# A change to a kernel

A Trainium2 kernel in raw Bass. Each change is traced through the code before it is run; then its result is given, and at the end why.

## The inputs

The reference program's inputs, by name, type and shape:

~~~text
x: float32 [8, 56, 128]
ctx_512: float32 [8, 1500, 64]
L0_attn_Wq: float32 [128, 128]
L0_attn_bq: float32 [128]
L0_attn_Wk: float32 [128, 128]
L0_attn_bk: float32 [128]
L0_attn_Wv: float32 [128, 128]
L0_attn_bv: float32 [128]
L0_attn_Wo: float32 [128, 128]
L0_attn_bo: float32 [128]
L0_xattn_ln1_g: float32 [128]
L0_xattn_ln1_b: float32 [128]
L0_xattn_ln2_g: float32 [128]
L0_xattn_ln2_b: float32 [128]
L0_xattn_a1_wq: float32 [16, 128, 32]
L0_xattn_a1_wk: float32 [16, 128, 32]
L0_xattn_a1_wv: float32 [16, 128, 32]
L0_xattn_a1_li1_w: float32 [512, 128]
L0_xattn_a1_li1_b: float32 [128]
L0_xattn_a1_lnx_g: float32 [128]
L0_xattn_a1_lnx_b: float32 [128]
L0_xattn_a1_lny_g: float32 [128]
L0_xattn_a1_lny_b: float32 [128]
L0_xattn_a1_ln3_g: float32 [128]
L0_xattn_a1_ln3_b: float32 [128]
L0_xattn_a1_li2_w: float32 [128, 512]
L0_xattn_a1_li2_b: float32 [512]
L0_xattn_a1_li3_w: float32 [512, 128]
L0_xattn_a1_li3_b: float32 [128]
L0_xattn_a2_wq: float32 [16, 128, 32]
L0_xattn_a2_wk: float32 [16, 64, 32]
L0_xattn_a2_wv: float32 [16, 64, 32]
L0_xattn_a2_li1_w: float32 [512, 128]
L0_xattn_a2_li1_b: float32 [128]
L0_xattn_a2_lnx_g: float32 [128]
L0_xattn_a2_lnx_b: float32 [128]
L0_xattn_a2_lny_g: float32 [64]
L0_xattn_a2_lny_b: float32 [64]
L0_xattn_a2_ln3_g: float32 [128]
L0_xattn_a2_ln3_b: float32 [128]
L0_xattn_a2_li2_w: float32 [128, 512]
L0_xattn_a2_li2_b: float32 [512]
L0_xattn_a2_li3_w: float32 [512, 128]
L0_xattn_a2_li3_b: float32 [128]
L0_ffn_weight: float32 [128, 128]
L0_ffn_bias: float32 [128]
L1_attn_conv_w: float32 [128, 4]
L1_attn_gate_w: float32 [128, 128]
L1_attn_gate_b: float32 [128]
L1_attn_mlp_up_w: float32 [512, 128]
L1_attn_mlp_up_b: float32 [512]
L1_attn_mlp_down_w: float32 [128, 512]
L1_attn_mlp_down_b: float32 [128]
L1_attn_state_in_w: float32 [512, 128]
L1_attn_state_out_w: float32 [128, 512]
L1_attn_state_decay_logit: float32 [4]
L1_attn_read_bits_w: float32 [18, 128]
L1_attn_write_bits_w: float32 [18, 128]
L1_attn_qkey_w: float32 [32, 128]
L1_attn_wkey_w: float32 [32, 128]
L1_attn_value_w: float32 [32, 128]
L1_attn_mem_out_w: float32 [128, 32]
L1_attn_write_gate_w: float32 [1, 128]
L1_attn_write_gate_b: float32 [1]
L1_attn_gate_long_w: float32 [1, 128]
L1_attn_gate_long_b: float32 [1]
L1_attn_gate_mem_w: float32 [1, 128]
L1_attn_gate_mem_b: float32 [1]
L1_xattn_Wq: float32 [128, 128]
L1_xattn_bq: float32 [128]
L1_xattn_Wk: float32 [64, 128]
L1_xattn_bk: float32 [128]
L1_xattn_Wv: float32 [64, 128]
L1_xattn_bv: float32 [128]
L1_xattn_Wo: float32 [128, 128]
L1_xattn_bo: float32 [128]
L1_ffn_gate_weight: float32 [8, 128]
L1_ffn_w_gate: float32 [8, 64, 128]
L1_ffn_w_up: float32 [8, 64, 128]
L1_ffn_w_down: float32 [8, 128, 64]
L1_ffn_ws_gate: float32 [128, 128]
L1_ffn_ws_up: float32 [128, 128]
L1_ffn_ws_down: float32 [128, 128]
~~~

## The kernel

This version passes the check below. Parts that the changes do not touch are left out, as marked.

~~~python
import itertools
from contextlib import ExitStack
import concourse.bass as bass
from concourse import mybir
F32 = mybir.dt.float32
BF16 = mybir.dt.bfloat16
I32 = mybir.dt.int32
ALU = mybir.AluOpType
ACT = mybir.ActivationFunctionType
X_AXIS = mybir.AxisListType.X
XY_AXES = mybir.AxisListType.XY
BATCH, SEQ, DM, CTX, CD = 8, 56, 128, 1500, 64
N = BATCH * SEQ
NP = N + 8
HEADS, TILES = 16, 4
PAIRS = BATCH // 2
CHUNKS, CP = 12, 125
ROWT = HEADS * SEQ // 128
TBLK, TB = 3, 500
HALF = N
# ... lines 21 to 28 left out
class Signal:
# ... lines 30 to 35 left out
    def count(self, product):
        return self.products.index(product) + 1
def build(nc, packs, where, ctx512, out):
    with ExitStack() as ctx:
# ... lines 40 to 57 left out
        def par(name, lo=0, hi=None, rows=128):
            p, at, n = where[name]
            return params[p][0:rows, at + lo:at + (n if hi is None else hi)]
        def col(name, j=0, rows=128):
            return par(name, j, j + 1, rows)
        psum = ctx.enter_context(nc.psum_tensor("psum", [128, 8, 512], F32))
        def bank(b, n=512, rows=128):
            return psum[0:rows, b, 0:n]
        raw = sb("raw", [CP, BATCH * CHUNKS, CD])
        normed = sb("nrm", [128, BATCH * CHUNKS, CD])
# ... lines 68 to 70 left out
        tokmem = sb("tok", [128, TOKENS, CHUNKS * 64])
        token_rows = [tokmem[:, i, :].bitcast(BF16) for i in range(TOKENS)]
        tok = [t[0:CP].rearrange("p (c d) -> p c d", d=128) for t in token_rows]
        highmem = sb("tok_high", [CP, TOKENS, CHUNKS * 65 // 2])
        tok1 = [highmem[:, i, :].bitcast(BF16).rearrange("p (c d) -> p c d", d=65) for i in range(TOKENS)]
        ident16 = sb("ident16", [128, 128], BF16)
# ... lines 77 to 79 left out
        csq = params["first"][0:CP, N:N + 24 * CD].rearrange("p (a b) -> p a b", b=CD)
# ... lines 81 to 97 left out
        def spare(lo, shape, rows=128):
            n = shape[0] * (shape[1] if len(shape) > 1 else 1)
            v = qmem[0:rows, lo:lo + n]
# ... lines 101 to 103 left out
        class Region:
            def __init__(self):
                self.at = 0
            def take(self, shape, dt=F32, rows=128):
# ... lines 108 to 111 left out
                v = scratch[0:rows, self.at:self.at + words]
# ... lines 113 to 121 left out
        R = Region()
        vS = R.take([PAIRS, 1024])
        sc = R.take([2, HEADS * SEQ])
        ex = R.take([2, HEADS * SEQ])
        pr_ = R.take([2, HEADS * 64])
# ... lines 127 to 130 left out
        R = Region()
        CR = {}
        for i in range(2):
            CR["ya", i] = R.take([CHUNKS * 128], BF16)
            CR["yb", i] = R.take([CHUNKS * 128], BF16)
        held = R.at
        for i in range(2):
            CR["qa", i] = R.take([896], BF16)
            CR["qb", i] = R.take([896], BF16)
        CR["p"] = R.take([RING, 896])
        CR["pl"] = R.take([RING, 896], BF16)
        usb = R.take([1024])
        mxp = R.take([ROWT, TBLK])
        nmx = R.take([8], BF16)
        un = kT[:, 0, 0:ROWT * CD].rearrange("p (r d) -> p r d", d=CD)
        rec = R.take([8])
        def p_high(slot):
            return CR["p"][0:CP, slot, :].bitcast(BF16).rearrange("p (n two) -> p n two", two=2)[:, :, 1]
# ... lines 149 to 152 left out
        stored = sem("stored")
        ln_cen, ln_sq, ln_var, ln_log, ln_rstd = (
            [sem(f"ln_{n}{p}") for p in range(2)] for n in ("cen", "sq", "var", "log", "rstd"))
        own_log, own_rstd = sem("own_log"), sem("own_rstd")
# ... lines 157 to 166 stand in the diff
        cx_sum, cx_cen, cx_sq, cx_var, cx_log, cx_rstd = (
            sem("ctx_" + n) for n in ("sum", "cen", "sq", "var", "log", "rstd"))
        def keep_warm(n, b=2, constant=None):
            constant = par("mean").bitcast(BF16) if constant is None else constant
            for _ in range(n):
                nc.tensor.matmul(bank(b, 256), constant[:, 0:128], constant, start=True, stop=True)
        HALVES = (slice(0, N // 2), slice(N // 2, N))
# ... lines 174 to 176 left out
        LEAD = (slice(0, 2 * SEQ), slice(2 * SEQ, N))
# ... lines 178 to 219 left out
        def sq_act(act, k, p, x=None, ready=None):
            cols = parts_of(k)[p]
            if x is None:
# ... lines 223 to 225 left out
            nc.scalar.activation(sq[:, cols], cen(k, p) if x is None else x[:, cols], ACT.Square).then_inc(ln_sq[p], 1)
# ... lines 227 to 272 left out
        def attn0_pe(pe):
# ... lines 274 to 283 left out
            for p in range(PAIRS + 1):
                if p < PAIRS:
# ... lines 286 to 301 left out
                    for h in range(HEADS):
# ... lines 303 to 310 left out
                if p:
# ... lines 312 to 315 left out
                    for h in range(HEADS):
# ... lines 317 to 379 left out
        def context_center(pool, g):
# ... lines 381 to 384 left out
            nc.gpsimd.tensor_tensor(nrm[:, crows(g), :], raw[:, crows(g), :], bc(csum[:, crows(g)], CD),
                                    ALU.subtract).then_inc(cx_cen, 1)
# ... lines 387 to 409 left out
        def self_pe(pe):
# ... lines 411 to 431 left out
            def scores(p):
# ... lines 433 to 537 left out
        def self_pool(pool):
            pool.wait_ge(loaded["third"], 16 * PIECES)
            pool.wait_ge(loaded["second"], 16)
            for p in pairs:
# ... lines 542 to 544 left out
                nc.gpsimd.tensor_tensor(
                    sc[:, p % 2, :].rearrange("p (x t) -> p x t", t=56),
                    ex[:, p % 2, :].rearrange("p (x t) -> p x t", t=56),
                    par("future").unsqueeze(1).to_broadcast([128, 16, 56]), ALU.mult).then_inc(*a1_pool.done(f"m{p}"))
# ... lines 549 to 615 left out
        class Mlp:
# ... lines 617 to 693 left out
            def residual_dve(self, dve, w, p, outer_of=None):
# ... lines 695 to 699 left out
                if outer_of is not None:
# ... lines 701 to 768 left out
        FRONT = [("Q", 0), ("Q", 1)] + [("M", u) for u in range(21)] + [("A", 0), ("A", 1)]
        LAG = 2
        SIDE = (0, 1, 7)
        def placement(front, outputs):
            at = [[] for _ in range(CHUNKS)]
# ... lines 774 to 784 left out
        class Cross:
            def __init__(self, tag, src, wk, wv):
                self.tag, self.src, self.wk, self.wv = tag, src, wk, wv
                (self.aux_ready, self.aux_freed, self.act_freed, self.scores, self.probs, self.pv_done, self.mean_turned, self.tok_high,
                 self.tok_set, self.tok1_set, self.ya_in, self.yb_in, self.q_high, self.max_set, self.rec_set, self.mean_set, self.low_dve,
                 self.low_pool, self.front_act, self.front_dve, self.front_low) = (
                    sem(f"{tag}_{n}") for n in (
                        "aux_ready", "aux_freed", "act_freed", "scores", "probs", "pv", "mean_turned", "tok_high", "tok_set", "tok1_set",
                        "ya_in", "yb_in", "q_high", "max_set", "rec_set", "mean_set", "low_dve", "low_pool",
                        "front_act", "front_dve", "front_low"))
# ... lines 795 to 797 left out
                for b in range(BATCH):
# ... lines 799 to 807 left out
                self.last = [(u, len(self.order) + k, BATCH - 1)
                             for k, u in enumerate([("N", 0), ("O", 0)])]
                self.order += [(u, b) for u, _, b in self.last]
            def plan(self):
                return FRONT, (1, 2, CHUNKS - 1)
            def place(self, b):
                return placement(b < BATCH - 1, b > 0)
            def owner(self, kind, b, c):
                return b - 1 if kind in "NO" else b + 1
            def low_on_pool(self, n):
                if n >= CHUNKS * (BATCH - 1) + 3:
                    return n % 2 == 0
                return n % CHUNKS not in self.low_dve_at
            def slot(self, h):
                return slot_of(h)
            def units_of(self, b, c):
                units = list(itertools.chain(*self.steps[b][c]))
                if c in (1, 2):
                    return [u for u in itertools.chain(*self.steps[b][1]) if u[0] == ("Q", c - 1)]
# ... lines 827 to 829 left out
            def freed(self, idx):
                return sum(u[0] not in "TN" and not self.on_act(u) and (u[0], b) != ("Q", 0) for u, b in self.order[:idx + 1])
            def freed_by_act(self, idx):
                return sum(u[0] != "N" and self.on_act(u) for u, b in self.order[:idx + 1])
            def home(self, idx):
                kind, k = self.order[idx][0]
                if idx >= len(self.front):
                    return SIDE[idx % 3]
                return (5, 0)[k] if kind == "Q" else (4, 5, 0)[(idx - 2) % 3]
            def wait_freed(self, eng, idx):
                u, b = self.order[idx]
                if u[0] == "N":
                    eng.wait_ge(self.mean_turned, 2 * b + 2)
                elif self.on_act(u):
                    eng.wait_ge(self.act_freed, self.freed_by_act(idx))
                else:
                    eng.wait_ge(self.aux_freed, self.freed(idx))
            def index(self, kind, k, b):
                return self.order.index(((kind, k), b))
            def pe_unit(self, pe, u, idx, b):
# ... lines 850 to 852 left out
                if kind == "Q" and k:
# ... lines 854 to 856 left out
                elif idx in (3, 4):
                    pe.wait_ge(self.front_low, idx - 2)
                B, i = self.home(idx), b % 2
                if kind == "Q":
                    if b:
                        self.wait_freed(pe, idx - 2)
                    for n in range(8):
                        for half in range(2):
                            j, r = n // 2, 2 * half + n % 2
                            rows = slice(64 * half, 64 * half + 64)
                            h = 4 * j + r
                            mm = nc.tensor.matmul(psum[0:65, self.home(idx + half), 56 * n:56 * n + 56],
                                                  par(self.wk, 65 * h, 65 * h + 65)[rows, :],
                                                  qT[rows, j, 56 * b:56 * b + 56], start=True, stop=True)
# ... lines 871 to 873 left out
                elif kind == "M":
                    if k == 0:
                        pe.wait_ge(self.ya_in, 16 * (b + 1))
                        if b:
                            pe.wait_ge(self.q_high, 2 * b)
# ... lines 879 to 895 stand in the diff
                        pair = un[:, 2 * q:min(2 * q + 2, ROWT), :].rearrange("p r d -> p (r d)")
                        mm = nc.tensor.transpose(psum[0:64 if q == 3 else 128, B, 128 * q:128 * q + 128], pair,
                                                 par("ident"))
                else:
                    pe.wait_ge(self.mean_turned, 2 * b + 2)
                    for h in range(HEADS):
                        j, r = h // 4, h % 4
                        mm = nc.tensor.matmul(psum[32 * r:32 * r + 32, B, 56 * j:56 * j + 56],
# ... lines 904 to 911 left out
            def pv(self, pe, n, half):
                b, c = n // CHUNKS, n % CHUNKS
                t, t1 = tok[b % TOKENS], tok1[b % TOKENS]
                sums = 6
                if half == 0:
                    pe.wait_ge(self.probs, n + 1)
# ... lines 918 to 922 left out
                    for r in range(ROWT):
                        rows = high[:, 128 * r:128 * r + 128]
                        nc.tensor.matmul(psum[:, sums, 65 * r:65 * r + 65], rows, t1[:, c, :],
                                         start=(c == 0 and r == 0), stop=False, skip_group_check=True)
                        nc.tensor.matmul(psum[:, sums, 65 * r:65 * r + 64], rows, t[:, c, 0:64],
                                         start=False, stop=False, skip_group_check=True)
                else:
                    self.wait_low(pe, n)
                    for r in range(ROWT):
                        mm = nc.tensor.matmul(psum[:, sums, 65 * r:65 * r + 65],
                                              CR["pl"][0:CP, n % RING, 128 * r:128 * r + 128], t1[:, c, :],
                                              start=False, stop=(c == CHUNKS - 1), skip_group_check=True)
# ... lines 935 to 958 stand in the diff
                    b, c = n // CHUNKS, n % CHUNKS
                    lots = list(self.steps[b][c])
                    def sums_of_earlier():
                        for half in range(2):
                            if lots:
                                for unit in lots.pop(0):
                                    self.pe_unit(pe, *unit)
                            if n >= LAG:
                                self.pv(pe, n - LAG, half)
                    if n == 0:
# ... lines 969 to 980 stand in the diff
                        self.pe_unit(pe, *unit)
                for n in range(CHUNKS * BATCH - LAG, CHUNKS * BATCH):
                    for half in range(2):
                        self.pv(pe, n, half)
                if projection is not None:
                    done = self.index("O", 0, BATCH - 2)
                    pe.wait_ge(self.probs, CHUNKS * BATCH)
                    projection(0, [HALVES[0]], self.act_freed, self.freed_by_act(done))
                    projection(1, [slice(N // 2, N - SEQ)], self.act_freed, self.freed_by_act(done))
                if projection is None:
                    pe.wait_ge(self.probs, CHUNKS * BATCH)
# ... lines 992 to 995 left out
                for unit in self.last:
                    keep_warm(4, 2 if projection is None else 4)
                    self.pe_unit(pe, *unit)
                if projection is None:
                    keep_warm(WARM_G, 2)
            def act_unit(self, act, u, idx, b):
                kind, k = u
                B, i = self.home(idx), b % 2
                if kind == "Q":
                    act.wait_ge(self.aux_ready, idx + 1)
                    if k == 0 and b >= 2:
                        self.wait_freed(act, self.index("A", 1, b - 2))
                    cols = slice(HALF * k, HALF * k + HALF)
                    nc.scalar.activation(CR["qa", i][0:64, cols], bank(B, HALF, 64), ACT.Copy)
                    ins = nc.scalar.activation(CR["qa", i][64:128, cols], bank(B, HALF, 64), ACT.Copy)
# ... lines 1011 to 1025 stand in the diff
                    if b:
                        act.wait_ge(self.aux_ready, self.index("O", 0, b - 1) + 1)
                    for odd in range(2):
                        tiles = 4 - odd
                        mine = usb[0:64, :].rearrange("p (q two t) -> p q two t", two=2, t=128)[:, 0:tiles, odd, :]
                        sums = psum[64 * odd:64 * odd + 64, B, 0:128 * tiles].rearrange("p (q t) -> p q t", t=128)
                        if self is cross1:
# ... lines 1033 to 1037 left out
                else:
                    nc.scalar.activation(oT[:, :, 56 * b:56 * b + 56],
                                         psum[:, B, 0:224].rearrange("p (j t) -> p j t", t=56), ACT.Copy
                                         ).then_inc(self.act_freed, 1)
            def front_high_act(self, act):
                act.wait_ge(self.aux_ready, 1)
                nc.scalar.activation(CR["qa", 0][0:64, 0:HALF], bank(self.home(0), HALF, 64), ACT.Copy
                                     ).then_inc(self.front_act, 1)
            def high_act(self, act, b, k):
                lot = slice(6 * k, 6 * k + 6)
                act.wait_ge(self.tok_high, 2 * b + k + 1)
                act.wait_ge(tok_ones, 2 * TOKENS + 1)
                nc.scalar.activation(tok1[b % TOKENS][:, lot, 0:64], tok[b % TOKENS][:, lot, 64:128], ACT.Copy
                                     ).then_inc(self.tok1_set, 1)
            def beside_act(self, act, b, c):
                if c == 7 and 0 < b < BATCH - 1:
# ... lines 1054 to 1059 stand in the diff
                    context_square(act, 3)
                if (b, c) == (0, 9):
                    context_rstd(act, 1)
            second_high = (0, 1)
            def run_act(self, act):
                for n in range(CHUNKS * BATCH):
                    b, c = n // CHUNKS, n % CHUNKS
                    units = self.units_of(b, c)
                    act.wait_ge(self.scores, n + 1)
                    if n >= RING:
                        act.wait_ge(self.pv_done, n - RING + 1)
                    S = 2 + 2 * (n % 2)
                    nc.scalar.activation(CR["p"][0:CP, n % RING, :].rearrange("p (f n) -> p f n", f=2),
                                         psum[0:CP, S:S + 2, 0:HALF], ACT.Exp).then_inc(self.probs, 1)
# ... lines 1074 to 1080 left out
            def low_part(self, eng, ops, n, done):
                eng.wait_ge(self.probs, n + 1)
                if n >= RING:
                    eng.wait_ge(self.pv_done, n - RING + 1)
                ops.tensor_tensor(CR["pl"][0:CP, n % RING, :], CR["p"][0:CP, n % RING, :], p_high(n % RING),
                                  ALU.subtract).then_inc(done, 1)
            def dve_unit(self, dve, u, idx, b):
                kind, k = u
                B, i = self.home(idx), b % 2
# ... lines 1090 to 1097 stand in the diff
                    nc.vector.tensor_reduce(mxp[:, r, t:t + 1], bank(B, TB), X_AXIS, ALU.max).then_inc(self.aux_freed, 1)
                    if k == 20:
                        dve.wait_ge(self.aux_freed, self.freed(idx))
                        nc.vector.tensor_reduce(nmx[:, 0:ROWT], mxp[:, :, :], X_AXIS, ALU.max,
                                                negate=True).then_inc(self.max_set, 1)
            def mean(self, dve, b):
                sums = psum[:, 6, 0:65 * ROWT].rearrange("p (r d) -> p r d", d=65)
                dve.wait_ge(self.pv_done, CHUNKS * (b + 1))
                nc.vector.reciprocal(rec[:, 0:ROWT], sums[:, :, 64]).then_inc(self.rec_set, 1)
                dve.wait_ge(self.rec_set, b + 1)
                if b:
                    dve.wait_ge(self.aux_ready, self.index("N", 0, b - 1) + 1)
                nc.vector.tensor_tensor(un, sums[:, :, 0:64], bc(rec[:, 0:ROWT], 64), ALU.mult).then_inc(self.mean_set, 1)
# ... lines 1111 to 1118 stand in the diff
                                      ).then_inc(self.front_dve, 1)
                dve.wait_ge(self.front_act, 1)
                dve.wait_ge(self.front_dve, 1)
                nc.vector.tensor_copy(CR["qa", 0][64:128, 0:2 * HALF], CR["qa", 0][0:64, 0:2 * HALF]
# ... lines 1123 to 1136 left out
            def run_dve(self, dve, projected=None):
                for n in range(CHUNKS * BATCH):
                    b, c = n // CHUNKS, n % CHUNKS
# ... lines 1140 to 1151 left out
                self.mean(dve, BATCH - 1)
                if projected is not None:
                    projected()
            def scale_tokens(self, pool, b, k):
                at = slice(CHUNKS * b + 6 * k, CHUNKS * b + 6 * k + 6)
                nc.gpsimd.tensor_tensor(nrm[:, at, :], nrm[:, at, :], bc(crstd[:, at], CD), ALU.mult
                                        ).then_inc(tok_scaled, 1)
            def split_tokens(self, pool, b, k):
                i, lot = b % TOKENS, slice(6 * k, 6 * k + 6)
                at = slice(CHUNKS * b + 6 * k, CHUNKS * b + 6 * k + 6)
                src = self.src[:, at, :]
                if self is cross1:
                    self.scale_tokens(pool, b, k)
                    pool.wait_ge(tok_scaled, 2 * b + k + 1)
                nc.gpsimd.tensor_copy(tok[i][:, lot, 64:128], src).then_inc(self.tok_high, 1)
                self.low_tokens(pool, b, k)
            def high_tokens(self, act, b, k):
                at = slice(CHUNKS * b + 6 * k, CHUNKS * b + 6 * k + 6)
                act.wait_ge(self.pv_done, CHUNKS * (b - 2))
                if self is cross1:
                    act.wait_ge(tok_scaled, 2 * b + k + 1)
                nc.scalar.activation(tok[b % TOKENS][:, 6 * k:6 * k + 6, 64:128], self.src[:, at, :], ACT.Copy
                                     ).then_inc(self.tok_high, 1)
            def low_tokens(self, pool, b, k):
                i, lot = b % TOKENS, slice(6 * k, 6 * k + 6)
                pool.wait_ge(self.tok_high, 2 * b + k + 1)
                nc.gpsimd.tensor_tensor(tok[i][:, lot, 0:64], self.src[:, CHUNKS * b + 6 * k:CHUNKS * b + 6 * k + 6, :],
                                        tok[i][:, lot, 64:128], ALU.subtract).then_inc(self.tok_set, 1)
            def run_pool(self, pool):
                for n in range(CHUNKS * BATCH):
                    b, c = n // CHUNKS, n % CHUNKS
                    if self.low_on_pool(n):
                        self.low_part(pool, nc.gpsimd, n, self.low_pool)
# ... lines 1185 to 1196 stand in the diff
                    sp.wait_ge(self.scores, CHUNKS * (b - 1))
# ... lines 1198 to 1204 stand in the diff
            units_last, second_high = (), (2, 3)
            def __init__(self, tag, src, wv):
                super().__init__(tag, src, None, wv)
                self.key_high, self.q_block, self.q_max = (sem(f"{tag}_{n}") for n in ("key_high", "q_block", "q_max"))
# ... lines 1209 to 1211 left out
            def place(self, b):
                at = [[] for _ in range(CHUNKS)]
                if b < BATCH - 1:
# ... lines 1215 to 1217 left out
                    at[11] += [[], [("A", 0)], [("A", 1)]]
                for c, lots in enumerate(at):
# ... lines 1220 to 1225 left out
                    if b < BATCH - 2 and 8 <= c < 11:
# ... lines 1227 to 1232 left out
            def low_on_pool(self, n):
                if n < CHUNKS:
                    return n not in (1, 2)
                return super().low_on_pool(n)
            def tokens_pool(self, pool, b, c):
                if b == 0 and c in (1, 2):
                    self.split_tokens(pool, 2, c - 1)
                if b and c == 5:
                    for k in range(2):
                        self.low_tokens(pool, b + 2, k)
            def keys_grouped(self, b):
                return self.key_in[b % 2], 16 * 12 * (b // 2 + 1)
            def units_of(self, b, c):
                return list(itertools.chain(*self.steps[b][c]))
            def home(self, idx):
                kind, k = self.order[idx][0]
# ... lines 1249 to 1255 stand in the diff
            def plain_queries(self, i):
                return CR["qb", i]
            def keys_high(self, i):
                return CR["yb", i]
            def keys_done(self, b):
                return self.freed(self.index("K", 2, b))
            def pe_unit(self, pe, u, idx, b):
                kind, k = u
                B, i = self.home(idx), b % 2
# ... lines 1265 to 1271 left out
                if kind == "K":
# ... lines 1273 to 1275 left out
                    cols = slice(512 * k, 512 * k + 512)
                    nc.tensor.matmul(bank(B), wk16[:, 0, :], CR["ya", i][:, cols], start=True, stop=False)
                    mm = nc.tensor.matmul(bank(B), wk16[:, 1, :], CR["ya", i][:, cols], start=False, stop=True)
                else:
# ... lines 1280 to 1286 left out
                    mm = nc.tensor.matmul(bank(B, TB), self.plain_queries(i)[:, 128 * r:128 * r + 128],
# ... lines 1288 to 1292 left out
            def maxima_pe(self, pe, beside):
                for k, u in enumerate(self.front[3:]):
                    self.pe_unit(pe, u, k + 3, 0)
                    for step in beside.get(u, ()):
# ... lines 1297 to 1302 stand in the diff
                    pe.wait_ge(self.q_block, b + 1)
                    pe.wait_ge(group_ones, 2)
                for g in range(4):
# ... lines 1306 to 1312 stand in the diff
                    super().act_unit(act, u, idx, b)
                    return
                act.wait_ge(self.aux_ready, idx + 1)
                if k == 0 and b >= 2:
                    act.wait_ge(*self.keys_grouped(b - 2))
                nc.scalar.activation(self.keys_high(b % 2)[:, 512 * k:512 * k + 512], bank(self.home(idx)), ACT.Identity,
# ... lines 1319 to 1327 left out
            def beside_act(self, act, b, c):
                if b and c in (2, 4) and b < BATCH - 2:
                    self.high_tokens(act, b + 2, c // 2 - 1)
                if c in (7, 8) and b < BATCH - 2:
                    self.high_act(act, b + 2, c - 7)
                if 4 <= c < 8 and b < BATCH - 1:
                    self.blocks_act(act, b + 1, (c - 4,))
            def dve_unit(self, dve, u, idx, b):
# ... lines 1336 to 1342 left out
                cols = slice(512 * k, 512 * k + 512)
                nc.vector.scalar_tensor_tensor(key_low[:, cols], bank(self.home(idx)), col("x_bk"),
                                               self.keys_high(b % 2)[:, cols], ALU.add, ALU.subtract
                                               ).then_inc(self.aux_freed, 1)
            def plain_dve(self, dve, b):
                dve.wait_ge(q_high, 1 if b < 2 else 2)
                nc.vector.tensor_tensor(self.plain_queries(b % 2).rearrange("p (h t) -> p h t", h=HEADS),
                                        q_plain[:, 56 * b:56 * b + 56].unsqueeze(1).to_broadcast([128, HEADS, SEQ]),
                                        par("x_heads").bitcast(BF16).rearrange("p (h t) -> p h t", h=HEADS), ALU.mult
# ... lines 1352 to 1363 left out
            def beside_dve(self, dve, b, c):
                if c == 10 and b < BATCH - 2:
                    self.plain_dve(dve, b + 2)
            def turn_tokens(self, sp, b):
                sp.wait_ge(self.tok_set, 2 * b + 2)
                if b >= 2:
                    sp.wait_ge(self.key_high, 3 * (b - 1))
                sp.dma_start_transpose(chunks_of(CR["ya", b % 2]), token_rows[b % TOKENS]
                                       ).then_inc(self.turned[b % 2], 16)
            def group_keys(self, sp, b):
                sp.wait_ge(self.aux_freed, self.keys_done(b))
                if b >= 2:
                    sp.wait_ge(self.scores, CHUNKS * (b - 1))
                for g in range(4):
                    for lot, part in enumerate((self.keys_high(b % 2), key_low, self.keys_high(b % 2))):
                        sp.dma_start(grouped[b % 2][32 * lot:32 * lot + 32, g, :], part[32 * g:32 * g + 32, :]
# ... lines 1380 to 1384 left out
        q2, q3 = (sig(n + "_pe", ["qa0", "qa1"] + [f"qb{j}" for j in range(4)]) for n in ("q2", "q3"))
        q2_act, q3_act = (sig(n + "_act", ["qa"] + [f"qb{j}" for j in range(4)]) for n in ("q2", "q3"))
        mlp1, mlp2, mlp3 = FirstMlp(), Mlp("mlp2", 6), Mlp("mlp3", 10, False)
        cross1 = Cross("cross1", nrm, "a2_wk", "a2_wv")
        cross2 = KeyCross("cross2", raw, "x_wv")
        REST = (3, 1, 7, 3)
        def lead_queries_pe(pe, w, x, ready, s):
            pe.wait_ge(*ready[0])
            for j in range(4):
                mm = nc.tensor.matmul(psum[:, 4, 112 * j:112 * j + 112], par(w, 128 * j, 128 * j + 128), x[:, LEAD[0]],
                                      start=True, stop=True)
                if j % 2:
                    mm.then_inc(*s.done(f"qa{j // 2}"))
        def rest_queries_pe(pe, w, x, ready, s, done, j):
# ... lines 1399 to 1402 left out
            nc.tensor.matmul(bank(REST[j], width(LEAD[1])), par(w, 128 * j, 128 * j + 128), x[:, LEAD[1]],
                             start=True, stop=True).then_inc(*s.done(f"qb{j}"))
        def lead_queries_act(act, scale, s, done):
            act.wait_ge(s.sem, s.count("qa1"))
            nc.scalar.activation(qT[:, 0:4, LEAD[0]], bank(4, 448).rearrange("p (j t) -> p j t", t=112),
                                 ACT.Copy, scale=scale).then_inc(*done.done("qa"))
        def rest_queries_act(act, scale, s, done):
            for j in range(4):
                act.wait_ge(s.sem, s.count(f"qb{j}"))
                nc.scalar.activation(qT[:, j, LEAD[1]], bank(REST[j], width(LEAD[1])), ACT.Identity,
                                     bias=0.0, scale=scale).then_inc(*done.done(f"qb{j}"))
# ... lines 1414 to 1423 left out
        def rest_plain_pe(pe, x, ready, j):
            if j == 0:
                pe.wait_ge(*ready[1])
                pe.wait_ge(q3_act.sem, q3_act.count("qa"))
# ... lines 1428 to 1430 left out
            nc.tensor.matmul(bank(REST[j], width(LEAD[1])), par("x_wq", 128 * j, 128 * j + 128), x[:, LEAD[1]],
                             start=True, stop=True).then_inc(*q3.done(f"qb{j}"))
# ... lines 1433 to 1436 left out
        def grouped_act(act, p):
            for g in range(4):
                act.wait_ge(q3.sem, q3.count(f"qb{g}" if p else "qa1"))
                src = bank(REST[g], width(LEAD[1])) if p else psum[:, 3, 112 * g:112 * g + 112]
                ins = nc.scalar.activation(qT[:, g, LEAD[p]], src, ACT.Identity, bias=bqs[:, g:g + 1], scale=Q_SCALE)
                if p and g < 3:
                    ins.then_inc(*q3_act.done(f"qb{g}"))
# ... lines 1444 to 1447 left out
            nc.scalar.activation(q_split[0:96, :, LEAD[p]], qT[0:96, 0:4, LEAD[p]], ACT.Copy
                                 ).then_inc(*q3_act.done("qb3" if p else "qa"))
        def low_queries_pool(pool, p):
            pool.wait_ge(q3_act.sem, q3_act.count("qb3" if p else "qa"))
            nc.gpsimd.tensor_tensor(q_split[64:96, :, LEAD[p]], qT[64:96, 0:4, LEAD[p]], q_split[64:96, :, LEAD[p]],
                                    ALU.subtract).then_inc(q_low, 1)
            pool.wait_ge(q_low, p + 1)
        def key_weights_pool(pool):
            pool.wait_ge(loaded["fifth"], 16 * PIECES)
            nc.gpsimd.memset(wk16[0:64, 1, :], 0.0).then_inc(key_weights_split, 1)
            pool.wait_ge(key_weights_split, 1)
            nc.gpsimd.tensor_copy(wk16[:, 0, :], par("x_wk")).then_inc(key_weights_split, 1)
            pool.wait_ge(key_weights_split, 2)
# ... lines 1461 to 1467 stand in the diff
            for i in range(2):
                nc.gpsimd.memset(words[96:97, 3072 * i:3072 * i + 3072], ONES).then_inc(group_ones, 1)
                pool.wait_ge(group_ones, i + 1)
        fp6_pe = sig("fp6_pe", ["wt", "xt", "xq0", "xq1", "out0", "out1"])
# ... lines 1472 to 1477 left out
        def quantize(dve, src, dst, rows, blocks, room):
            t, c, y = (room[k][0:rows, 0:32 * blocks].rearrange("p (a b) -> p a b", b=32) for k in range(3))
            am, scl, inv = (am6[0:rows, k, 0:blocks] for k in range(3))
# ... lines 1481 to 1488 left out
            link(dve, nc.vector.tensor_tensor(t, y, t, ALU.subtract))
# ... lines 1490 to 1540 left out
        R = Region()
        R.at = held
        xp = R.take([BATCH, SEQ + 3])
# ... lines 1544 to 1569 left out
        R = Region()
# ... lines 1571 to 1575 left out
        def mem_pool_early(pool):
            pool.wait_ge(cross1.act_freed, cross1.total_units())
# ... lines 1578 to 1591 left out
        def mem_pe_run(pe):
# ... lines 1593 to 1604 left out
            for b, n in ((5, "a"), (6, "b"), (4, "c"), (3, "r")):
                rows = slice(64, 128) if n == "r" else slice(0, 64)
                nc.tensor.matmul(bank(b, N, 64), par("form_" + n)[rows].bitcast(BF16), bits[rows], start=True, stop=True
# ... lines 1608 to 1612 left out
            for b, l, r in ((3, fa, fb), (5, fc, fr)):
                for h in range(2):
                    for g in range(4):
                        rows, cols = slice(32 * h, 32 * h + 8), slice(112 * g, 112 * g + 112)
                        mm = nc.tensor.matmul(psum[0:112, b + h, cols], l[rows, cols], r[rows, cols],
# ... lines 1618 to 1658 left out
            for p, cols in enumerate(HALVES):
                nc.tensor.matmul(psum[:, 1 + p, cols], par("mem_out", rows=32), readT[0:32, cols], start=True, stop=True
# ... lines 1661 to 1707 left out
            pool.wait_ge(m_dve.sem, m_dve.count("par"))
# ... lines 1709 to 1762 left out
            nc.vector.scalar_tensor_tensor(flat(er), two_banks(5), 5.0, wide("earlier"), ALU.is_gt, ALU.mult
                                           ).then_inc(*m_dve.done("er"))
# ... lines 1765 to 1908 left out
        def moe_dve(dve):
            dve.wait_ge(e_act.sem, e_act.count("score"))
            other = rs[:, :, :].unsqueeze(2).to_broadcast([112, 4, 8, 8])
# ... lines 1912 to 1915 left out
            link(dve, nc.vector.tensor_tensor(ge[:, :, :], ge[:, :, :],
                                              par("lower_index", rows=112).unsqueeze(1).to_broadcast([112, 4, 64]),
# ... lines 1918 to 1951 left out
        def _(sp):
            def in_pieces(p):
                n = packs[p].shape[1]
                for k in range(PIECES):
                    cols = slice(n * k // PIECES, n * (k + 1) // PIECES)
                    sp.dma_start(params[p][:, cols], packs[p][:, cols]).then_inc(loaded[p], 16)
            for p in ("first", "second"):
                sp.dma_start(params[p][:, :], packs[p]).then_inc(loaded[p], 16)
            for g in range(PAIRS):
                dst = raw[:, crows(g), :].rearrange("p (b c) d -> p b (c d)", b=2)
                src = ctx512[2 * g:2 * g + 2].rearrange("b (p c) d -> p b (c d)", c=CHUNKS)
                if g:
                    sp.wait_ge(a0_dve.sem, a0_dve.count(f"s{g-1}"))
                for rows in (slice(0, EVEN), slice(EVEN, CP)):
                    sp.dma_start(dst[rows], src[rows]).then_inc(raw_loaded[g], 16)
            sp.wait_ge(a0_dve.sem, a0_dve.count(f"s{PAIRS-1}"))
            in_pieces("third")
            sp.wait_ge(a1_act.sem, a1_act.count(f"o{PAIRS-1}"))
            sp.wait_ge(tok_ones, 2 * TOKENS + 1)
            cross1.turn_tokens(sp, 0)
            cross1.turn_tokens(sp, 1)
            sp.wait_ge(mlp1.dve.sem, mlp1.dve.count("res1"))
            in_pieces("fourth")
            for b in range(2, BATCH):
                cross1.turn_tokens(sp, b)
            sp.wait_ge(mlp2.dve.sem, mlp2.dve.count("res1"))
            in_pieces("fifth")
            cross2.turn_tokens(sp, 0)
            cross2.turn_tokens(sp, 1)
            for b in range(BATCH):
                if b == 1:
                    cross2.turn_tokens(sp, 2)
                cross2.group_keys(sp, b)
                if 1 < b < BATCH - 1:
                    cross2.turn_tokens(sp, b + 1)
            for p, cols in enumerate(HALVES):
                sp.wait_ge(*both(ln_c, "x6")[p])
                sp.dma_start(out[:, cols], t2[:, cols]).then_inc(stored, 16)
            sp.wait_ge(stored, 32)
        @block.gpsimd
        def _(pool):
# ... lines 1993 to 1997 left out
            nc.gpsimd.tensor_copy(ident16[:, :], par("ident")).then_inc(tok_ones, 1)
# ... lines 1999 to 2006 left out
            keys = par("a2_wk").rearrange("p (h d) -> p h d", d=65)[:, :, 0:64]
            nc.gpsimd.tensor_tensor(keys, keys, par("lnyg2").unsqueeze(1).to_broadcast([128, HEADS, CD]), ALU.mult
                                    ).then_inc(key_scaled, 1)
            pool.wait_ge(key_scaled, 1)
            self_pool(pool)
            pool.wait_ge(a1_dve.sem, a1_dve.count(f"p{PAIRS-1}"))
            pool.wait_ge(cx_rstd, 1)
            for k in range(2):
                cross1.split_tokens(pool, 0, k)
# ... lines 2016 to 2021 stand in the diff
            cross1.run_pool(pool)
            group_ones_pool(pool)
            mem_pool_early(pool)
            pool.wait_ge(mlp2.dve.sem, mlp2.dve.count("xo1"))
            cross2.split_tokens(pool, 0, 0)
# ... lines 2027 to 2029 left out
            cross2.split_tokens(pool, 0, 1)
# ... lines 2031 to 2035 left out
            cross2.split_tokens(pool, 1, 0)
# ... lines 2037 to 2039 left out
            cross2.split_tokens(pool, 1, 1)
# ... lines 2041 to 2045 left out
        def _(act):
# ... lines 2047 to 2063 left out
            cross1.front_high_act(act)
            for k in range(2):
                cross1.high_act(act, 0, k)
# ... lines 2067 to 2073 left out
            for u in FRONT[-2:]:
                cross1.copy_act(act, u, cross1.index(*u, 0), 0)
            cross1.run_act(act)
# ... lines 2077 to 2101 left out
            for u in FRONT[-2:]:
                cross2.copy_act(act, u, cross2.index(*u, 0), 0)
# ... lines 2104 to 2108 left out
        def _(dve):
# ... lines 2110 to 2125 left out
            cross1.front_dve_run(dve, {
# ... lines 2127 to 2129 left out
            cross1.run_dve(dve, lambda: mlp2.first_dve(dve, "a2", xa, 0))
# ... lines 2131 to 2164 left out
        def _(pe):
# ... lines 2166 to 2184 left out
            cross1.front_pe(pe, q2_act, {
                ("Q", 1): [lambda: mlp1.large_down_pe(pe, (0, 1))], ("M", 2): [lambda: mlp1.large_down_pe(pe, (2, 3))],
# ... lines 2187 to 2189 left out
            cross1.run_pe(pe, q2_act, lambda *projected: mlp2.proj_pe(pe, "a2", *projected))
            mlp2.proj_pe(pe, "a2", 1, [slice(N - SEQ, N)], cross1.act_freed, cross1.total_units())
# ... lines 2192 to 2292 left out
def _packs(i):
# ... lines 2294 to 2297 left out
    def rows(v, n=128):
# ... lines 2299 to 2342 left out
    A = "L1_attn_"
# ... lines 2344 to 2388 left out
        at, cols = 0, []
# ... lines 2390 to 2414 left out
~~~

## The check

Each version is built for the chip and then run in the instruction-level simulator with its race detector on. The run must end, and the outputs must be finite and agree with the reference within bounds. A version can fail by a data race, a semaphore race, a deadlock, NaN or inf, wrong values, a read of memory that it has not written, or a refusal by the build. The simulator fills memory that was never written with NaN and refuses most reads of bytes that still belong to an earlier tile.

## Change 1, to the kernel above

~~~diff
--- before.py
+++ after.py
@@ -157,10 +157,19 @@
         tok_ones = sem("token_ones")
         tok_scaled = sem("token_scaled")
         y_ones = sem("y_ones")
+        ONES = 1.0 + 16256.0 / 2 ** 23
+        def fold_keys_pool(pool):
+            keys = par("a2_wk").rearrange("p (h d) -> p h d", d=65)
+            nc.gpsimd.tensor_copy(keys[:, :, 64:65], keys[:, :, 0:1]).then_inc(key_scaled, 1)
+            pool.wait_ge(key_scaled, 2)
+            nc.gpsimd.tensor_tensor(keys[:, :, 0:64], keys[:, :, 0:64], keys[:, :, 64:65].to_broadcast([128, HEADS, CD]),
+                                    ALU.subtract).then_inc(key_scaled, 1)
+            pool.wait_ge(key_scaled, 3)
         def y_ones_set(pool):
             for i in range(2):
-                nc.gpsimd.memset(CR["yb", i][64:65, :], 1.0).then_inc(y_ones, 1)
-                pool.wait_ge(y_ones, i + 1)
+                for k in range(2):
+                    nc.gpsimd.memset(CR["yb", i][64 * k:64 * k + 1, :].bitcast(F32), ONES).then_inc(y_ones, 1)
+                    pool.wait_ge(y_ones, 2 * i + k + 1)
         pads_set = sem("pads_set")
         key_scaled = sem("key_weights_scaled")
         warm_set = sem("warm_set")
@@ -879,17 +888,18 @@
                         else:
                             pe.wait_ge(self.front_dve, 2)
                         if b < 3:
-                            pe.wait_ge(y_ones, 2)
+                            pe.wait_ge(y_ones, 4)
                     r, t = k // TBLK, k % TBLK
                     mm = nc.tensor.matmul(bank(B, TB), CR["qa", i][:, 128 * r:128 * r + 128],
                                           chunks_of(CR["ya", i])[:, 4 * t:4 * t + 4, 0:CP], start=True, stop=True)
                 elif kind == "A":
                     if k == 0:
                         pe.wait_ge(self.max_set, b + 1)
-                    for r in range(4 * k, min(4 * k + 4, ROWT)):
-                        mm = nc.tensor.matmul(psum[:, B, 128 * (r % 4):128 * (r % 4) + 128],
-                                              nmx[:, r:r + 1].to_broadcast([128, 128]), ident16[:, :],
-                                              start=True, stop=True)
+                    for r in range(3 * k, 3 * k + 4):
+                        lo, hi = max(128 * r, HALF * k), min(128 * r + 128, HALF * k + HALF)
+                        mm = nc.tensor.matmul(psum[:, B, lo - HALF * k:hi - HALF * k],
+                                              nmx[:, r:r + 1].to_broadcast([128, 128]),
+                                              ident16[:, lo - 128 * r:hi - 128 * r], start=True, stop=True)
                 elif kind == "N":
                     pe.wait_ge(self.mean_set, b + 1)
                     for q in range(4):
@@ -935,24 +945,35 @@
                     mm.then_inc(self.pv_done, 1)
             def front_pe(self, pe, act_done, beside):
                 pe.wait_ge(act_done.sem, act_done.count("qa"))
-                pe.wait_ge(key_scaled, 1)
+                pe.wait_ge(key_scaled, 3)
                 for k, u in enumerate(FRONT):
                     self.pe_unit(pe, u, k, 0)
                     for step in beside.get(u, ()):
                         step()
             def scores_pe(self, pe, n):
-                b, c, i = n // CHUNKS, n % CHUNKS, n // CHUNKS % 2
-                S = 2 + 2 * (n % 2)
-                for lhs, rhs, rows in ((CR["ya", i], CR["qa", i], 128), (CR["yb", i], CR["qb", i], 65)):
-                    if c == 0 and rows != 128:
-                        self.wait_freed(pe, self.index("A", 1, b))
-                        pe.wait_ge(self.yb_in, 16 * (b + 1))
-                        pe.wait_ge(self.front_low, 2)
+                if n % 2:
+                    return
+                b, i = n // CHUNKS, n // CHUNKS % 2
+                chunk = lambda m: slice(128 * (m % CHUNKS), 128 * (m % CHUNKS) + 128)
+                for m in (n, n + 1):
+                    if m >= 2:
+                        pe.wait_ge(self.probs, m - 1)
                     for f in range(2):
-                        mm = nc.tensor.matmul(bank(S + f, HALF), lhs[0:rows, 128 * c:128 * c + 128],
-                                              rhs[0:rows, HALF * f:HALF * f + HALF],
-                                              start=(rows == 128), stop=(rows != 128), skip_group_check=True)
-                return mm
+                        nc.tensor.matmul(bank(2 + 2 * (m % 2) + f, HALF), CR["ya", i][:, chunk(m)],
+                                         CR["qa", i][:, HALF * f:HALF * f + HALF], start=True, stop=False,
+                                         skip_group_check=True)
+                if n % CHUNKS == 0:
+                    self.wait_freed(pe, self.index("A", 1, b))
+                    pe.wait_ge(self.yb_in, 32 * (b + 1))
+                    pe.wait_ge(self.front_low, 2)
+                for m in (n, n + 1):
+                    for f in range(2):
+                        rows = slice(64 * f, 64 * f + 64)
+                        mm = nc.tensor.matmul(bank(2 + 2 * (m % 2) + f, HALF), CR["yb", i][rows, chunk(m)],
+                                              CR["qb", i][rows, HALF * f:HALF * f + HALF], start=False, stop=True,
+                                              skip_group_check=True)
+                        if f:
+                            mm.then_inc(self.scores, 1)
             def run_pe(self, pe, start, projection=None):
                 pe.wait_ge(start.sem, start.count("qb3"))
                 for n in range(CHUNKS * BATCH):
@@ -969,12 +990,7 @@
                         keep_warm(8)
                     if c == 0 and b:
                         sums_of_earlier()
-                    if n >= 2:
-                        pe.wait_ge(self.probs, n - 1)
-                    if n < 2:
-                        self.wait_freed(pe, self.index("A", 1, 0))
-                    mm = self.scores_pe(pe, n)
-                    mm.then_inc(self.scores, 1)
+                    self.scores_pe(pe, n)
                     if c or not b:
                         sums_of_earlier()
                     for unit in itertools.chain(*lots):
@@ -1011,15 +1027,18 @@
                     ins.then_inc(self.q_high, 1)
                 elif self.on_act(u):
                     self.copy_act(act, u, idx, b)
-            def shift_row(self, i):
-                return CR["qb", i], 64
+            def shift_row(self, i, k):
+                return CR["qb", i], 64 * k
             def copy_act(self, act, u, idx, b):
                 kind, k = u
                 B, i = self.home(idx), b % 2
                 lo, hi = (0, 512) if k == 0 else (512, 896)
                 act.wait_ge(self.aux_ready, idx + 1)
                 if kind == "A":
-                    tile, row = self.shift_row(i)
+                    if b and self is cross1:
+                        self.wait_freed(act, self.index("Q", 1, b))
+                    lo, hi = HALF * k, HALF * k + HALF
+                    tile, row = self.shift_row(i, k)
                     nc.scalar.activation(tile[row:row + 1, lo:hi], psum[row:row + 1, B, 0:hi - lo], ACT.Copy
                                          ).then_inc(self.act_freed, 1)
                 elif kind == "N":
@@ -1054,6 +1073,8 @@
                     self.high_act(act, b + 1, 1)
                 if c == 8 and b < BATCH - 2:
                     self.high_act(act, b + 2, 0)
+                if c in (4, 5) and b < BATCH - 2:
+                    self.high_tokens(act, b + 2, c - 4)
                 if (b, c) == (1, 4):
                     decay_act(act)
                 if (b, c) == (0, 4):
@@ -1090,8 +1111,8 @@
                 if kind == "Q":
                     dve.wait_ge(self.q_high, 2 * (b - 1) + k + 1)
                     cols = slice(HALF * k, HALF * k + HALF)
-                    nc.vector.tensor_tensor(CR["qb", i][0:64, cols], bank(B, HALF, 64), CR["qa", i][0:64, cols],
-                                            ALU.subtract).then_inc(self.aux_freed, 1)
+                    nc.vector.tensor_tensor(CR["qb", i][64 * k:64 * k + 64, cols], bank(B, HALF, 64),
+                                            CR["qa", i][0:64, cols], ALU.subtract).then_inc(self.aux_freed, 1)
                 elif kind == "M":
                     dve.wait_ge(self.aux_ready, idx + 1)
                     r, t = k // TBLK, k % TBLK
@@ -1111,8 +1132,8 @@
             def front_low_dve(self, dve, k):
                 dve.wait_ge(self.front_act, 1)
                 cols = slice(HALF * k, HALF * k + HALF)
-                nc.vector.tensor_tensor(CR["qb", 0][0:64, cols], bank(self.home(k), HALF, 64), CR["qa", 0][0:64, cols],
-                                        ALU.subtract).then_inc(self.front_low, 1)
+                nc.vector.tensor_tensor(CR["qb", 0][64 * k:64 * k + 64, cols], bank(self.home(k), HALF, 64),
+                                        CR["qa", 0][0:64, cols], ALU.subtract).then_inc(self.front_low, 1)
             def front_dve_run(self, dve, beside):
                 dve.wait_ge(self.aux_ready, 2)
                 nc.vector.tensor_copy(CR["qa", 0][0:64, HALF:2 * HALF], bank(self.home(1), HALF, 64)
@@ -1185,12 +1206,14 @@
                     if b < BATCH - 2:
                         self.tokens_pool(pool, b, c)
             def tokens_pool(self, pool, b, c):
-                if c in (1, CHUNKS - 1):
-                    if b:
-                        pool.wait_ge(self.pv_done, CHUNKS * b)
+                if c == 1:
                     if b == 2:
                         pool.wait_ge(cx_rstd, 2)
-                    self.split_tokens(pool, b + 2, int(c > 1))
+                    for k in range(2):
+                        self.scale_tokens(pool, b + 2, k)
+                if c == CHUNKS - 1:
+                    for k in range(2):
+                        self.low_tokens(pool, b + 2, k)
             def turn_tokens(self, sp, b):
                 sp.wait_ge(self.tok_set, 2 * b + 2)
                 if b >= 2:
@@ -1198,7 +1221,11 @@
                 sp.dma_start_transpose(chunks_of(CR["ya", b % 2]), token_rows[b % TOKENS]
                                        ).then_inc(self.ya_in, 16)
                 sp.wait_ge(self.ya_in, 16 * (b + 1))
-                sp.dma_start(CR["yb", b % 2][0:64, :], CR["ya", b % 2][64:128, :]).then_inc(self.yb_in, 16)
+                if b:
+                    sp.wait_ge(self.yb_in, 32 * b)
+                for k in range(2):
+                    sp.dma_start(CR["yb", b % 2][64 * k + 1:64 * k + 64, :], CR["ya", b % 2][65:128, :]
+                                 ).then_inc(self.yb_in, 16)
             def total_units(self):
                 return self.freed_by_act(len(self.order) - 1)
         class KeyCross(Cross):
@@ -1249,7 +1276,7 @@
                 if idx >= len(self.front):
                     return SIDE[idx % 3]
                 return (4, 5, 6)[k] if kind == "K" else (0, 6, 4)[(idx - 3) % 3]
-            def shift_row(self, i):
+            def shift_row(self, i, k):
                 return CR["qa", i], 96
             def block_queries(self, i):
                 return CR["qa", i]
@@ -1297,6 +1324,8 @@
                         step()
             def scores_pe(self, pe, n):
                 b, c, i = n // CHUNKS, n % CHUNKS, n // CHUNKS % 2
+                if n >= 2:
+                    pe.wait_ge(self.probs, n - 1)
                 if c == 0:
                     self.wait_freed(pe, self.index("A", 1, b))
                     pe.wait_ge(*self.keys_grouped(b))
@@ -1306,7 +1335,7 @@
                     mm = nc.tensor.matmul(psum[:, 2 + 2 * (n % 2) + g // 2, 224 * (g % 2):224 * (g % 2) + 224],
                                           grouped[i][0:97, g, 128 * c:128 * c + 128],
                                           self.block_queries(i)[0:97, 224 * g:224 * g + 224], start=True, stop=True)
-                return mm
+                mm.then_inc(self.scores, 1)
             def act_unit(self, act, u, idx, b):
                 kind, k = u
                 if kind != "K":
@@ -1461,7 +1490,6 @@
             nc.gpsimd.tensor_tensor(wk16[64:128, 1, :], par("x_wk")[64:128, :], wk16[64:128, 0, :], ALU.subtract
                                     ).then_inc(key_weights_split, 1)
             pool.wait_ge(key_weights_split, 3)
-        ONES = 1.0 + 16256.0 / 2 ** 23
         def group_ones_pool(pool):
             pool.wait_ge(cross1.tok_set, 2 * BATCH)
             pool.wait_ge(cross1.low_pool, sum(cross1.low_on_pool(n) for n in range(CHUNKS * BATCH)))
@@ -2016,6 +2044,7 @@
             pool.wait_ge(cross1.tok_set, 2)
             pool.wait_ge(a1_act.sem, a1_act.count(f"o{PAIRS-1}"))
             y_ones_set(pool)
+            fold_keys_pool(pool)
             pool.wait_ge(*both(ln_b, "xn")[0])
             for k in range(2):
                 cross1.split_tokens(pool, 1, k)
~~~

### Trace

1. The diff, in order.
- New `ONES`, `fold_keys_pool` (`a2_wk` columns 0:65 per head, `key_scaled` to 3), and `y_ones_set` writing rows 0 and 64 of both `yb` (`y_ones` to 4).
- `pe_unit`: wait `y_ones` 4; the "A" outputs are cut at 448 columns instead of 512.
- `front_pe`: `key_scaled` 3.
- `scores_pe`: pairs of chunks over banks 2 to 5, low part as two K=64 matmuls, `scores` incremented inside.
- `run_pe`: the `probs` wait moves and the `n < 2` wait goes.
- `shift_row`/`copy_act`: shift in row 64k, columns 448k on.
- `beside_act`: `high_tokens` at c 4, 5.
- DVE Q units and `front_low_dve`: output rows 64k of `qb`.
- `tokens_pool`: scale at c 1, low part at c 11.
- `turn_tokens`: two 63-row DMAs into `yb`, 32 per batch.
- `KeyCross`: `shift_row` signature, own `probs` wait, own increment. `ONES` moved up, `fold_keys_pool` called.

2. Folding keys. Does the value survive? Column 64 receives column 0, then `keys[:, :, 0:64]` loses column 64, so column 0 becomes exactly 0. Cross1 tokens are centred over 64 dims and scaled, so they sum to about zero; a constant removed from every key dim leaves the score alone. Low-query row 0 is then zero and free for the shift. Pool waits 2 and 3 order the steps; PE waits 3. The scratch column reaches only PSUM row 64 of the Q outputs, and the readers take 64 rows.

3. Ones. `1.0 + 16256/2**23` has bits 0x3F803F80, two bf16 ones. 1536 bf16 give 768 words. Increments 2i+k+1 run 1 to 4, and PE waits 4. The DMAs write rows 1:64 and 65:128 from `ya` rows 65:128, 63 rows each, so the ones rows stay.

4. `yb_in`: can batch b+1's increments fill batch b's count? `sp.wait_ge(self.yb_in, 32 * b)` stands before the next batch's DMAs, so a count of 32(b+1) comes only from completed DMAs. Overwriting `yb[b%2]` still follows `scores` 12(b-1).

5. "A" columns. k=0: r 0..3, the last with lo=384, hi=448, ident 0:64. k=1: r=3 gives 448:512, out 0:64, ident 64:128; r=6 gives out 320:448. `copy_act` takes 448 from row 0 or 64 into the same half. In `KeyCross` row 96 receives 0:448 and 448:896. All 896 are covered.

6. Shift against low queries in the same `qb` row. For b>0, `wait_freed(act, index("Q", 1, b))` orders it. For b=0 there is no such wait, but PE at idx 3 and 4 waits `front_low` 1 and 2 before later producing A, whose `aux_ready` the copy waits on. Ordered. The DVE subtraction has both inputs starting at partition 0, in PSUM and SBUF, and output at 64; nothing illegal there.

7. Row tiles. The low matmuls of f=0 use rows 0:64 and go to banks 2 and 4; f=1 uses rows 64:128 and goes to banks 3 and 5. Different row tiles never share a bank here, which is the case the Trainium skill's PSUM page warns about.

8. Tokens. At batch b, c=1, Pool scales b+2 (`tok_scaled` 2b+5, 2b+6). ACT at c=4, 5 waits those values and `pv_done` 12b, then increments `tok_high`; Pool at c=11 waits `tok_high`. `high_act(b+2, 0)` at c=8 needs 2b+5, given at c=4. No cycle shows.

9. Pair timing of scores, n=12: m=12 waits `probs` 11, m=13 waits `probs` 12. Exp 11 needs `scores` 12, given at n=10. Progress holds; the reuse of banks 2 to 5 by exp is covered for m>=2.

10. First pair, n=0. The removed lines were `if n < 2: self.wait_freed(pe, self.index("A", 1, 0))`, placed before any score matmul. Now m=0 and m=1 both skip the `probs` wait, and the first loop issues start=True matmuls to banks 2, 3 and, for m=1, 2 + 2*1 + f = 4 and 5. Only afterwards comes `self.wait_freed(pe, self.index("A", 1, b))`. Who else uses banks 4 and 5 at that time?

11. FRONT has 2 + 21 + 2 = 25 units, so A0 is idx 23 and A1 idx 24, under `home`'s front branch `(4, 5, 0)[(idx - 2) % 3]`: 21 % 3 = 0 gives bank 4, and 22 % 3 = 1 gives bank 5. PE writes the turned maxima there; ACT reads `psum[row:row + 1, B, 0:hi - lo]` out of banks 4 and 5 in `copy_act` and then increments `act_freed`.

12. Does anything else hold PE back? After `front_pe`, `run_pe` waits `start.count("qb3")` on `q2_act`. On ACT the A copies stand directly before `cross1.run_act(act)`, so the query copies come earlier in its queue; their increment says nothing of the A copies. Then `keep_warm(8)` writes bank 2 only, and `sums_of_earlier` runs after the scores at n=0. `front_pe`'s `beside` steps are partly left out; the printed ones are MLP matmuls, none of which shows an `act_freed` wait. The old explicit wait was the visible protection.

13. Consequence: the PE write of rows 0:128, columns 0:448 of banks 4 and 5 is unordered against the ACT read of rows 0 and 64, same columns. The Trainium skill's PSUM page says two engines on one bank and quadrant at once collide, and nothing arbitrates. Even without overlap in time, overwritten maxima would spoil the shift. The happens-before edge is absent on every schedule, so a race detector can see it.

14. Cross2: its `scores_pe` still waits A1 first at c=0 and handles one chunk per call, so the same hole is absent. Later cross1 batches put A in banks 0 and 1 by SIDE, clear of 2 to 5.

15. Weighing: folding, counts and DMA groups close. The one open point is the first pair's write of banks 4 and 5 ahead of the wait for the front A copies. Forecast: the run is expected to stop on a data race in PSUM between the PE high-part scores of chunk 1 and ACT's `copy_act`. Residual doubt lies in the unprinted `beside` steps.

Verdict before the run: it fails with a data race (chance of passing: 10 in 100).

### Result

The version failed with a data race.

~~~text
PsumBankConflict: PSUM bank conflict (core 0): Activation READ(psum) and the earlier PE WRITE(psum) both use PSUM bank 4, partitions 0-31, and nothing orders them: the earlier instruction is PE instruction #886 and engine Activation is only synchronized with PE instructions through #871.
Prior Instruction I-4878 :  PE Matmult out=[dt.float32@psum_set+2048:[[4096, 128], [1, 448]]] in=[dt.bfloat16@scratch_set+6144:[[22600, 128], [1, 448]], dt.bfloat16@scratch_set+128:[[22600, 128], [1, 128]]] start_tensor_calc=True stop_tensor_calc=False tile_size=(128, 128) tile_position=(0, 0) 
Current Instruction I-1127 : ACT Activation wait:S[cross1_aux_ready]>=24 out=[dt.bfloat16@scratch_set+7040:[[22600, 1], [1, 448]]] in=[dt.float32@psum_set+2048:[[4096, 1], [1, 448]], 0, 1, 0] func=ActivationFunctionType.Copy  update:S[cross1_act_freed]++1
~~~

## Trying a fix

Steps 10 to 13 found it: PE #886 is chunk 1's high matmul into bank 4, and the ACT read waiting `cross1_aux_ready` >= 24 is the A0 copy. Bank 5 with A1 has the same hole. The repair must supply the lost `act_freed` wait before the first pair only.

~~~diff
--- before.py
+++ after.py
@@ -956,4 +956,6 @@
                 b, i = n // CHUNKS, n // CHUNKS % 2
                 chunk = lambda m: slice(128 * (m % CHUNKS), 128 * (m % CHUNKS) + 128)
+                if n == 0:
+                    self.wait_freed(pe, self.index("A", 1, 0))
                 for m in (n, n + 1):
                     if m >= 2:
~~~

The wait counts both front copies, so banks 4 and 5 are read before chunk 1 overwrites them. Both copies precede `run_act` and need only `aux_ready` 24 and 25, already issued by PE, so no cycle arises; the later wait at n=0 is redundant. Later cross1 batches keep A in banks 0 and 1. The remaining risk is a fault that the early stop hid, in the row tiles, the token hand-over or the rounding of the folded keys. Chance of passing: 83 in 100.

The patched version passed the check.

The run confirms that waiting for both front copies before the first pair clears the report; the patched version was not run on a chip. The patch is a cure: it puts back an order that the data needs. It gives up one overlap, since chunk 0's high matmuls in banks 2 and 3 wait as well, as they did before the change. The wait's count rests on `on_act`, which is left out.

## Why change 1 failed

The deciding rule is on the Trainium skill's PSUM page: two engines on one bank and quadrant must be kept apart in time, and the hardware does not arbitrate. Before the change, the `n < 2` wait ahead of `scores_pe` kept the front copies before the first scores. A chip would be exposed too: the accesses can collide, or the scores can overwrite the maxima before the copy. How often is not shown.

The trace in hindsight. The forecast was right, and by the reported cause; steps 10 to 13 decided it. Step 12 left a doubt about unprinted `beside` steps; the message settles it, since ACT and this write are unordered. The trace named no second fault.

To carry over. When a loop is regrouped, or a wait in it is moved or removed, list which PSUM banks it writes ahead of each remaining wait and which earlier reads of those banks by another engine may still be open, and check that some order still puts every such read before the write.
